# A change to a kernel

A Trainium2 kernel in Tile. Each change is traced through the code before it is run; then its result is given, and at the end why.

## The inputs

From the reference program:

~~~python
kernel_name = 'mk_seq_preln_d1_jaxref_r4_ae8c2d'
_drawn_inputs = setup_inputs
def setup_inputs(seed: int=0):
    np.random.seed(seed)
    _w = jnp.asarray
    def _L0_attn_setup():
        import jax, jax.numpy as jnp
        import numpy as np
        B, N, DIM, H = (2, 512, 256, 16)
        DH = DIM // H
        SCALE = DH ** (-0.5)
        def _rotary_emb(n, d, dtype):
            inv_freq = 1.0 / 10000.0 ** (jnp.arange(0, d, 2, dtype=jnp.float32) / d)
            freqs = jnp.outer(jnp.arange(n, dtype=jnp.float32), inv_freq)
            return jnp.concatenate([freqs, freqs], axis=-1).astype(dtype)
        def _rotate_half(x):
            x1, x2 = jnp.split(x, 2, axis=-1)
            return jnp.concatenate([-x2, x1], axis=-1)
        def _apply_rotary(freqs, t):
            return t * jnp.cos(freqs) + _rotate_half(t) * jnp.sin(freqs)
        key = jax.random.key(seed)
        ks = jax.random.split(key, 4)
        x = jax.random.normal(ks[0], (B, N, DIM), dtype=jnp.float32)
        Wq = jax.random.normal(ks[1], (DIM, DIM), dtype=jnp.float32) * DIM ** (-0.5)
        Wkv = jax.random.normal(ks[2], (DIM, DIM), dtype=jnp.float32) * DIM ** (-0.5)
        Wout = jax.random.normal(ks[3], (DIM, DIM), dtype=jnp.float32) * DIM ** (-0.5)
        bout = jnp.zeros((DIM,), dtype=jnp.float32)
        return {'x': x, 'Wq': Wq, 'Wkv': Wkv, 'Wout': Wout, 'bout': bout}
    _L0_attn_in = _L0_attn_setup()
    def _L0_ffn_setup():
        import jax, jax.numpy as jnp
        import numpy as np
        B, S, D = (4, 1024, 256)
        DD = 4 * D
        N_EXPERTS = 8
        CAPACITY = 1.0
        LN_EPS = 1e-05
        key = jax.random.key(seed)
        ks = jax.random.split(key, 8)
        s1 = 1.0 / np.sqrt(D)
        s2 = 1.0 / np.sqrt(DD)
        return {'x': jax.random.normal(ks[0], (B, S, D), jnp.float32), 'gate_w': jax.random.normal(ks[1], (N_EXPERTS, D), jnp.float32) * 0.02, 'ln_w': jnp.ones((D,), jnp.float32), 'ln_b': jnp.zeros((D,), jnp.float32), 'fc1s': jax.random.normal(ks[2], (N_EXPERTS, DD, D), jnp.float32) * s1, 'b1s': jax.random.normal(ks[3], (N_EXPERTS, DD), jnp.float32) * s1, 'fc2s': jax.random.normal(ks[4], (N_EXPERTS, D, DD), jnp.float32) * s2, 'b2s': jax.random.normal(ks[5], (N_EXPERTS, D), jnp.float32) * s2}
    _L0_ffn_in = _L0_ffn_setup()
    _d = {'L0_attn_x': _L0_attn_in['x'], 'L0_attn_Wq': _L0_attn_in['Wq'], 'L0_attn_Wkv': _L0_attn_in['Wkv'], 'L0_attn_Wout': _L0_attn_in['Wout'], 'L0_attn_bout': _L0_attn_in['bout'], 'L0_ffn_gate_w': _L0_ffn_in['gate_w'], 'L0_ffn_ln_w': _L0_ffn_in['ln_w'], 'L0_ffn_ln_b': _L0_ffn_in['ln_b'], 'L0_ffn_fc1s': _L0_ffn_in['fc1s'], 'L0_ffn_b1s': _L0_ffn_in['b1s'], 'L0_ffn_fc2s': _L0_ffn_in['fc2s'], 'L0_ffn_b2s': _L0_ffn_in['b2s']}
    _x0 = _d['L0_attn_x']
    _d['L0_attn_x'] = jax.random.normal(jax.random.fold_in(jax.random.key(seed), 1), (8, 1024, 256), dtype=_x0.dtype)
    del _x0
    return _d
def setup_inputs(seed=0):
    import zlib
    import numpy as np
    out = dict(_drawn_inputs(seed))
    spreads = {'L0_attn_bout': (0.0, 0.1), 'L0_ffn_ln_w': (1.0, 0.6), 'L0_ffn_ln_b': (0.0, 0.8)}
    factors = {'L0_ffn_b1s': 8.0, 'L0_ffn_b2s': 8.0}
    for name, (base, spread) in spreads.items():
        noise = np.random.default_rng([zlib.crc32(name.encode()), seed]).standard_normal(out[name].shape)
        drawn = base * np.exp(spread * noise) if base else spread * noise
        out[name] = jnp.asarray(drawn.astype(out[name].dtype))
    for name, factor in factors.items():
        out[name] = (out[name] * factor).astype(out[name].dtype)
    return out
~~~

## The kernel

This version passes the check below.

~~~python
from contextlib import ExitStack
import concourse.bass as bass
import concourse.tile as tile
from concourse import mybir
from concourse.masks import make_identity
from concourse._compat import with_exitstack
F32 = mybir.dt.float32
F32R = mybir.dt.float32r
BF16 = mybir.dt.bfloat16
I32 = mybir.dt.int32
AF = mybir.ActivationFunctionType
ALU = mybir.AluOpType
AX = mybir.AxisListType
PSUM = bass.MemoryType.PSUM
DRAM = bass.MemoryType.DRAM
P = 128
H = 16
DH = 16
HS = 32
EPS = 1e-5
@with_exitstack
def preln_attention_moe_kernel(
    ctx: ExitStack,
    tc: tile.TileContext,
    x: bass.AP,
    wq: bass.AP,
    wkv: bass.AP,
    wout: bass.AP,
    bout: bass.AP,
    gate_t: bass.AP,
    ln_w: bass.AP,
    ln_b: bass.AP,
    fc1_t: bass.AP,
    b1_t: bass.AP,
    fc2_t: bass.AP,
    b2: bass.AP,
    cos_t: bass.AP,
    sin_t: bass.AP,
    out: bass.AP,
):
    nc = tc.nc
    B, N, D = x.shape
    E = gate_t.shape[1]
    FF = fc1_t.shape[2]
    T = N // P
    DC = D // P
    FC = FF // P
    NT = B * T
    K = B * N // E
    KT = K // P
    ROW = D + E
    NG = H // 4
    QW = 512
    assert DC == 2 and T == 8 and N == 2 * QW and K % (4 * P) == 0 and KT <= 8
    const = ctx.enter_context(tc.tile_pool(name="const", bufs=1))
    dram = ctx.enter_context(tc.tile_pool(name="scratch", bufs=1, space=DRAM))
    rows_d = dram.tile([B * N, ROW], F32, name="rows_d")
    out_rows = out.rearrange("b n d -> (b n) d")
    ident = const.tile([P, P], F32, name="ident")
    make_identity(nc, ident)
    mhalf = const.tile([P, T], F32, name="mhalf")
    nc.gpsimd.memset(mhalf, -0.5)
    scores = const.tile([P, E, NT], F32, name="scores")
    with ExitStack() as actx:
        wts = actx.enter_context(tc.tile_pool(name="wts", bufs=1))
        side = actx.enter_context(tc.tile_pool(name="side", bufs=2))
        one = actx.enter_context(tc.tile_pool(name="one", bufs=1))
        kq = actx.enter_context(tc.tile_pool(name="kq", bufs=3))
        prob = actx.enter_context(tc.tile_pool(name="prob", bufs=6))
        small = actx.enter_context(tc.tile_pool(name="small", bufs=2))
        ps_e = actx.enter_context(tc.tile_pool(name="ps_e", bufs=2, space=PSUM))
        ps_m = actx.enter_context(tc.tile_pool(name="ps_m", bufs=4, space=PSUM))
        actx.enter_context(tc.manual_schedule())
        T2 = T // 2
        LEAD = 13
        xt_first = side.tile([P, T2, D], F32, tag="x", name="x_0_0")
        nc.sync.dma_start(xt_first, x[0, 0:QW, :].rearrange("(t p) d -> p t d", p=P))
        wqkv = wts.tile([P, DC, 2, D], F32, name="wqkv")
        nc.scalar.dma_start(wqkv[:, :, 0, :], wq.rearrange("(c p) d -> p c d", p=P))
        nc.scalar.dma_start(wqkv[:, :, 1, :], wkv.rearrange("(c p) d -> p c d", p=P))
        cos = wts.tile([P, T, DH // 2], F32, name="cos")
        nc.sync.dma_start(cos, cos_t.rearrange("(t p) d -> p t d", p=P))
        sin = wts.tile([P, T, 2, DH // 2], F32, name="sin")
        nc.sync.dma_start(
            sin.rearrange("p t a d -> p t (a d)"), sin_t.rearrange("(t p) d -> p t d", p=P)
        )
        wo = wts.tile([P, DC, D], F32, name="wo")
        gate = wts.tile([P, DC, HS], F32, name="gate")
        bo = wts.tile([P, D], F32, name="bo")
        VS = DH + 1
        v_bufs = []
        for i in range(2):
            t_ = wts.tile([P, T, H * VS + HS - VS], F32, name=f"v{i}")
            (nc.vector if i == 0 else nc.gpsimd).memset(t_, 1.0)
            v_bufs.append(t_)
        blank = wts.tile([P, 2, QW], F32, name="blank")
        nc.vector.memset(blank, 0.0)
        top_bufs = []
        for i in range(2):
            t_ = wts.tile([P, 2, QW], F32R, name=f"top{i}")
            nc.vector.tensor_copy(t_, blank)
            top_bufs.append(t_)
        ones_f = wts.tile([P, P], F32, name="ones_f")
        nc.vector.memset(ones_f, 1.0)
        ones_r = wts.tile([P, P], F32R, name="ones_r")
        nc.vector.tensor_copy(ones_r, ones_f)
        def load_late_weights():
            nc.sync.dma_start(wo, wout.rearrange("(c p) d -> p c d", p=P))
            nc.gpsimd.memset(gate, 0.0)
            nc.sync.dma_start(gate[:, :, 0:E], gate_t.rearrange("(c p) e -> p c e", p=P))
            nc.sync.dma_start(bo, bout.to_broadcast([P, D]))
        halves, outs, grp = {}, {}, {}
        class Task:
            def __init__(self, gen, after=None):
                self.gen, self.after, self.ready, self.kind = gen, after, -(10**6), "s"
            def advance(self, now):
                got = next(self.gen, None)
                if got is None:
                    self.kind = None
                    if self.after is not None:
                        self.after()
                elif isinstance(got, int):
                    self.ready, self.kind = now + got, "s"
                else:
                    self.kind = got
        def row_stats(src, tag):
            mv = small.tile([P, T2, 2], F32, tag=f"mv_{tag}", name=f"mv_{tag}")
            for t in range(T2):
                if t % 2 == 0:
                    yield "s"
                st = small.tile([P, nc.vector.BN_STATS_DIM], F32, tag="bnst", name="bnst", bufs=4)
                nc.vector.bn_stats(st, src[:, t, :])
                nc.vector.bn_aggr(mv[:, t, :], st)
            ve = small.tile([P, T2], F32, tag=f"ve_{tag}", name=f"ve_{tag}")
            nc.gpsimd.tensor_scalar(ve, mv[:, :, 1], EPS, None, ALU.add)
            rstd = small.tile([P, T2], F32, tag=f"rs_{tag}", name=f"rs_{tag}")
            nc.gpsimd.tensor_tensor(rstd, ve, mhalf[:, 0:T2], ALU.pow)
            return mv, rstd
        def scaled(eng, dst, src, stats):
            mv, rstd = stats
            for t in range(T2):
                eng.tensor_scalar(
                    dst[:, t, :], src[:, t, :], mv[:, t, 0:1], rstd[:, t : t + 1],
                    ALU.subtract, ALU.mult,
                )
        def transposed(src):
            pt = ps_m.tile([P, QW], F32, tag="m", name="ps_t")
            for t in range(T2):
                nc.tensor.transpose(pt[:, t * P : (t + 1) * P], src(t), ident)
            return pt
        def rotate(b, t, pp, qk):
            hd = DH // 2
            first = b == 0
            eng = nc.vector if first else nc.gpsimd
            if first:
                pe = side.tile([P, 2 * D], F32, tag="pe", name="pe")
                raw = pp
            else:
                pe = side.tile([P, 2 * D], F32, tag="pe", name="pe")
                nc.scalar.copy(pe, pp)
                raw = pe
            v4 = raw.rearrange("p (h a d) -> p h a d", a=2, d=hd)
            u = side.tile([P, 2 * H, DH], F32, tag="u", name="u")
            for a in range(2):
                s3 = sin[:, t, a, :].unsqueeze(1).to_broadcast([P, 2 * H, hd])
                eng.tensor_tensor(u[:, :, a * hd : (a + 1) * hd], v4[:, :, 1 - a, :], s3, ALU.mult)
            c4 = cos[:, t, :].unsqueeze(1).unsqueeze(1).to_broadcast([P, 2 * H, 2, hd])
            eng.tensor_tensor(pe.rearrange("p (h a d) -> p h a d", a=2, d=hd), v4, c4, ALU.mult)
            nc.gpsimd.tensor_tensor(
                qk.rearrange("p a d -> p (a d)"), pe, u.rearrange("p h d -> p (h d)"), ALU.add
            )
            kd = v_bufs[b % 2][:, t, 0 : H * VS].rearrange("p (h d) -> p h d", d=VS)[:, :, 0:DH]
            nc.gpsimd.tensor_copy(kd, qk[:, 1, :].rearrange("p (h d) -> p h d", d=DH))
        def split_halves(b, hf, c, s, pt):
            q_d, k_d = halves[b]
            hi = side.tile([P, QW], F32R, tag="hi", name="hi")
            lo = side.tile([P, QW], F32R, tag="lo", name="lo")
            if b == 0:
                nc.scalar.copy(hi, pt)
                nc.vector.tensor_tensor(lo, pt, hi.bitcast(F32), ALU.subtract)
            else:
                full = side.tile([P, QW], F32, tag="full", name="full")
                nc.scalar.copy(full, pt)
                nc.gpsimd.tensor_copy(hi, full)
                nc.gpsimd.tensor_tensor(lo, full, hi.bitcast(F32), ALU.subtract)
            rows = slice(c * P, (c + 1) * P)
            for part, src_t in enumerate((hi, lo)):
                if s == 0:
                    dst = q_d[hf, rows, 2 * part : 2 * part + 2, :]
                else:
                    dst = k_d[rows, part::2, hf * QW : (hf + 1) * QW]
                nc.sync.dma_start(dst, src_t.bitcast(F32).unsqueeze(1).to_broadcast([P, 2, QW]))
        def load_x(b, hf):
            xt = side.tile([P, T2, D], F32, tag="x", name=f"x_{b}_{hf}")
            nc.sync.dma_start(
                xt, x[b, hf * QW : (hf + 1) * QW, :].rearrange("(t p) d -> p t d", p=P)
            )
            return xt
        def prologue(b):
            q_d = dram.tile([2, D, 4, QW], F32, tag="q_d", name=f"q_d{b}", bufs=2)
            k_d = dram.tile([D, 4, N], F32, tag="k_d", name=f"k_d{b}", bufs=2)
            halves[b] = (q_d, k_d)
            if b == 0:
                xts = [xt_first, load_x(b, 1)]
            else:
                xts = [load_x(b, hf) for hf in range(2)]
                yield 2
            qks = []
            for hf in range(2):
                stats = yield from row_stats(xts[hf], "a")
                xn = one.tile([P, T2, D], F32, tag="n", name=f"xn_{b}_{hf}")
                scaled(nc.vector if b == 0 else nc.gpsimd, xn, xts[hf], stats)
                yield 3
                yield "x"
                xnT = one.tile([P, DC, QW], F32, tag="T", name=f"xnT_{b}_{hf}")
                for c in range(DC):
                    pt = transposed(lambda t: xn[:, t, c * P : (c + 1) * P])
                    nc.scalar.copy(xnT[:, c, :], pt)
                qk = side.tile([P, T2, 2, D], F32, tag="qk", name=f"qk_{b}_{hf}")
                qks.append(qk)
                for j in range(T2):
                    yield "x"
                    pp = ps_m.tile([P, QW], F32, tag="m", name="ps_p")
                    for c in range(DC):
                        nc.tensor.matmul(
                            pp,
                            lhsT=xnT[:, c, j * P : (j + 1) * P],
                            rhs=wqkv[:, c].rearrange("p a d -> p (a d)"),
                            start=(c == 0),
                            stop=(c == DC - 1),
                        )
                    rotate(b, T2 * hf + j, pp, qk[:, j])
            for hf in range(2):
                if hf == 1:
                    yield 2
                for c in range(DC):
                    yield "x"
                    for s in range(2):
                        pt = transposed(lambda j: qks[hf][:, j, s, c * P : (c + 1) * P])
                        split_halves(b, hf, c, s, pt)
        def load_keys(i):
            b, g = divmod(i, NG)
            k = kq.tile([P, 2, N], F32R, tag="k", name=f"k_{i}")
            for pair in range(2):
                d0 = DH * (4 * g + 2 * pair)
                nc.sync.dma_start(
                    k.bitcast(F32)[:, pair, :],
                    halves[b][1][d0 : d0 + 2 * DH].rearrange("d j n -> (d j) n"),
                )
            grp[i] = {"k": k, "q": []}
        def load_queries(i, hf):
            b, g = divmod(i, NG)
            q = kq.tile([P, 2, QW], F32R, tag="q", name=f"q_{i}_{hf}", bufs=4)
            for pair in range(2):
                d0 = DH * (4 * g + 2 * pair)
                nc.sync.dma_start(
                    q.bitcast(F32)[:, pair, :],
                    halves[b][0][hf, d0 : d0 + 2 * DH].rearrange("d j n -> (d j) n"),
                )
            grp[i]["q"].append(q)
        def row_max(i, step, h):
            t, kh = divmod(step, 2)
            k, q = grp[i]["k"], grp[i]["q"][t // T2]
            if step % T == 0 and h == 0:
                grp[i]["nm"] = small.tile([P, 2, 4, T2], F32, tag="nm", name="nm")
            pt = ps_m.tile([P, QW], F32, tag="m", name="ps_x")
            r, j = 64 * (h % 2), t % T2
            nc.tensor.matmul(
                pt,
                lhsT=q[r : r + 64, h // 2, j * P : (j + 1) * P],
                rhs=k[r : r + 64, h // 2, kh * QW : (kh + 1) * QW],
                start=True,
                stop=True,
            )
            nc.vector.tensor_reduce(
                grp[i]["nm"][:, kh, h, j : j + 1], pt, AX.X, ALU.max, negate=True
            )
        def lay_max(i, hf):
            nm = grp[i]["nm"]
            both = small.tile([P, 4, T2], F32, tag="both", name="both")
            nc.vector.tensor_tensor(both, nm[:, 0], nm[:, 1], ALU.min)
            parts = small.tile([P, 4, 2, T2], F32R, tag="parts", name="parts")
            nc.vector.tensor_copy(parts[:, :, 0, :], both)
            nc.vector.tensor_tensor(
                parts[:, :, 1, :], both, parts[:, :, 0, :].bitcast(F32), ALU.subtract
            )
            yield "y"
            pt = ps_m.tile([P, QW], F32, tag="m", name="ps_l")
            nc.tensor.transpose(
                pt[0 : 8 * T2, 0:P],
                parts.bitcast(F32).rearrange("p h s t -> p (h s t)"),
                ident,
            )
            rows = small.tile([8 * T2, P], F32, tag="mrows", name="mrows")
            nc.scalar.copy(rows, pt[0 : 8 * T2, 0:P])
            top = top_bufs[hf]
            for h in range(4):
                for part in range(2):
                    r = 64 * (h % 2) + part
                    nc.sync.dma_start(
                        top.bitcast(F32)[r : r + 1, h // 2, :],
                        rows[T2 * (2 * h + part) : T2 * (2 * h + part + 1), :],
                    )
        def score_pass(i, half, kt, h, last, pt):
            k, q = grp[i]["k"], grp[i]["q"][half]
            r, pair = 64 * (h % 2), h // 2
            nc.tensor.matmul(
                pt[:, h % 2, :],
                lhsT=ones_r[r : r + 64, :]
                if last
                else k[r : r + 64, pair, kt * P : (kt + 1) * P],
                rhs=(top_bufs[half] if last else q)[r : r + 64, pair, :],
                start=not last,
                stop=last,
            )
        def step_pair(pair, max_job, exp_job):
            e0, e1 = 2 * pair, 2 * pair + 1
            if exp_job is None:
                for h in (e0, e1):
                    row_max(*max_job, h)
                return None
            pt = ps_e.tile([P, 2, QW], F32, tag="e", name="ps_s")
            if max_job is not None:
                row_max(*max_job, e0)
            score_pass(*exp_job, e1, False, pt)
            score_pass(*exp_job, e0, False, pt)
            score_pass(*exp_job, e1, True, pt)
            score_pass(*exp_job, e0, True, pt)
            e = prob.tile([P, 2, QW], F32, tag="e", name="e")
            nc.scalar.activation(
                e.rearrange("p h q -> p (h q)"),
                pt.rearrange("p h q -> p (h q)"),
                AF.Exp,
                scale=DH**-0.5,
            )
            if max_job is not None:
                row_max(*max_job, e1)
            return e
        def weigh_values(i, half, chunk):
            b, g = divmod(i, NG)
            pa = ps_m.tile([P, QW], F32, tag="m", name="ps_av")
            for n, (kt, es) in enumerate(chunk):
                for h in range(4):
                    c = VS * (4 * g + h)
                    nc.tensor.matmul(
                        pa[HS * h : HS * (h + 1), :],
                        lhsT=v_bufs[b % 2][:, kt, c : c + HS],
                        rhs=es[h // 2][:, h % 2, :],
                        start=(n == 0),
                        stop=(n == len(chunk) - 1),
                    )
            if chunk[0][0] == 0:
                grp[i]["av"] = small.tile([P, QW], F32, tag="av", name="av")
                nc.scalar.copy(grp[i]["av"], pa)
            else:
                av = grp[i]["av"]
                part = small.tile([P, QW], F32, tag="avp", name="avp", bufs=3)
                nc.scalar.copy(part, pa)
                nc.gpsimd.tensor_tensor(av, av, part, ALU.add)
                if chunk[-1][0] == T - 1:
                    urgent.append(Task(divide(i, half, av)))
        def divide(i, half, av):
            b, g = divmod(i, NG)
            yield 2
            yield "x"
            pt = ps_m.tile([P, T2, 4, HS], F32, tag="m", name="ps_d")
            for t in range(T2):
                nc.tensor.transpose(
                    pt[:, t].rearrange("p h d -> p (h d)"), av[:, t * P : (t + 1) * P], ident
                )
            if b not in outs:
                outs[b] = side.tile([P, T, D], F32, tag="ao", name=f"ao_{b}")
            rden = small.tile([P, T2, 4, 1], F32, tag="rden", name="rden")
            nc.vector.reciprocal(rden, pt[:, :, :, DH : DH + 1])
            dst = outs[b][:, T2 * half : T2 * (half + 1), 4 * g * DH : 4 * (g + 1) * DH]
            nc.vector.tensor_tensor(
                dst.rearrange("p t (h d) -> p t h d", h=4),
                pt[:, :, :, 0:DH],
                rden.to_broadcast([P, T2, 4, DH]),
                ALU.mult,
            )
            finished[(i, half)] = True
        finished = {}
        def epilogue(b, hf):
            ao = outs[b]
            tok = slice(hf * QW, (hf + 1) * QW)
            xt = one.tile([P, T2, D], F32, tag="xr", name=f"xr_{b}_{hf}")
            nc.sync.dma_start(xt, x[b, tok, :].rearrange("(t p) d -> p t d", p=P))
            nc.gpsimd.tensor_tensor(
                xt, xt, bo.unsqueeze(1).to_broadcast([P, T2, D]), ALU.add
            )
            yield "x"
            aoT = one.tile([P, DC, QW], F32, tag="aoT", name=f"aoT_{b}_{hf}")
            for c in range(DC):
                pt = transposed(lambda t: ao[:, T2 * hf + t, c * P : (c + 1) * P])
                nc.scalar.copy(aoT[:, c, :], pt)
            for t2 in range(T2 // 2):
                yield "x"
                po = ps_m.tile([P, 2, D], F32, tag="m", name="ps_o")
                for j in range(2):
                    t = 2 * t2 + j
                    for c in range(DC):
                        nc.tensor.matmul(
                            po[:, j, :],
                            lhsT=aoT[:, c, t * P : (t + 1) * P],
                            rhs=wo[:, c, :],
                            start=(c == 0),
                            stop=(c == DC - 1),
                        )
                sl = xt[:, 2 * t2 : 2 * t2 + 2, :]
                nc.vector.tensor_tensor(sl, po, sl, ALU.add)
            stats = yield from row_stats(xt, "b")
            xf = one.tile([P, T2, D], F32, tag="xf", name=f"xf_{b}_{hf}")
            scaled(nc.gpsimd, xf, xt, stats)
            nc.gpsimd.tensor_tensor(xt, xt, xf, ALU.add)
            nc.sync.dma_start(out[b, tok, :].rearrange("(t p) d -> p t d", p=P), xt)
            yield 2
            stats = yield from row_stats(xf, "c")
            rows = side.tile([P, T2, ROW], F32, tag="rows", name=f"rows_{b}_{hf}")
            scaled(nc.gpsimd, rows[:, :, 0:D], xf, stats)
            yield "x"
            xfT = one.tile([P, DC, QW], F32, tag="aoT", name=f"xfT_{b}_{hf}")
            for c in range(DC):
                pt = transposed(lambda t: xf[:, t, c * P : (c + 1) * P])
                nc.scalar.copy(xfT[:, c, :], pt)
            yield "y"
            pg = ps_m.tile([P, QW], F32, tag="m", name="ps_g")
            for c in range(DC):
                for t in range(T2):
                    nc.tensor.matmul(
                        pg[HS * t : HS * (t + 1), 0:P],
                        lhsT=gate[:, c, :],
                        rhs=xfT[:, c, t * P : (t + 1) * P],
                        start=(c == 0),
                        stop=(c == DC - 1),
                    )
            lg = small.tile([P, P], F32, tag="lg", name="lg")
            nc.scalar.copy(lg, pg[:, 0:P])
            yield "y"
            pl = ps_m.tile([P, QW], F32, tag="m", name="ps_gt")
            nc.tensor.transpose(pl[:, 0:P], lg, ident)
            pl = pl[:, 0:P].rearrange("p (t e) -> p t e", t=T2)[:, :, 0:E]
            lm = small.tile([P, T2], F32, tag="lm", name="lm")
            nc.vector.tensor_reduce(lm, pl, AX.X, ALU.max)
            z = small.tile([P, T2, E], F32, tag="z", name="z")
            nc.vector.tensor_tensor(
                z, pl, lm.unsqueeze(2).to_broadcast([P, T2, E]), ALU.subtract
            )
            nc.scalar.activation(z, z, AF.Exp)
            yield "s"
            sm = small.tile([P, T2], F32, tag="sm", name="sm")
            nc.vector.tensor_reduce(sm, z, AX.X, ALU.add)
            rs = small.tile([P, T2], F32, tag="rsm", name="rsm")
            nc.vector.reciprocal(rs, sm)
            sc = rows[:, :, D:ROW]
            nc.vector.tensor_tensor(sc, z, rs.unsqueeze(2).to_broadcast([P, T2, E]), ALU.mult)
            t0 = b * T + hf * T2
            nc.gpsimd.tensor_copy(scores[:, :, t0 : t0 + T2].rearrange("p e t -> p t e"), sc)
            nc.sync.dma_start(
                rows_d[t0 * P : (t0 + T2) * P, :].rearrange("(t p) d -> p t d", p=P), rows
            )
        urgent, starts, ends = [], [], []
        n_steps = B * NG * 2 * T
        ready = {}
        def run_pieces(s, heavy, light=True):
            for tasks in (urgent, starts, ends):
                first = tasks is not urgent
                for task in list(tasks)[: 1 if first else None]:
                    if task.ready > s or task.kind == "x" and heavy < 1:
                        continue
                    if task.kind == "y" and not light:
                        continue
                    if task.kind == "x":
                        heavy -= 1
                    task.advance(s)
                    if task.kind is None:
                        tasks.remove(task)
        def finish(tasks):
            while tasks:
                task = tasks[0]
                task.advance(0)
                if task.kind is None:
                    tasks.remove(task)
        def mark_ready(b):
            def mark():
                ready[b] = True
            return mark
        loads = []
        for i in range(B * NG):
            loads.append((16 * (i - 2) if i > 2 else -(10**6), i // NG, load_keys, (i,)))
            for hf in range(2):
                n = 2 * i + hf
                loads.append((8 * (n - 3) if n > 3 else -(10**6), i // NG, load_queries, (i, hf)))
        def run_loads(s):
            while loads and loads[0][0] <= s and ready.get(loads[0][1]):
                _, _, fn, args = loads.pop(0)
                fn(*args)
        starts.append(Task(prologue(0), mark_ready(0)))
        finish(starts)
        run_loads(-(10**6))
        load_late_weights()
        before = []
        for s in range(-LEAD, n_steps + 1):
            i, step = divmod(s, 2 * T)
            b, g = divmod(i, NG)
            half, kt = divmod(step, T)
            m = s + LEAD
            mi, mstep = divmod(m, 2 * T)
            with_max, with_exp = m < n_steps, 0 <= s < n_steps
            if with_max and mstep == 0 and mi % NG == 0 and not ready.get(mi // NG):
                finish(starts)
            if s >= 0 and g == 0 and step == 0 and b + 1 < B:
                starts.append(Task(prologue(b + 1), mark_ready(b + 1)))
                while len(ends) > 2:
                    finish(ends[:1])
                    ends.pop(0)
            run_loads(s)
            if with_exp or with_max:
                es = []
                for pair in range(2):
                    es.append(
                        step_pair(
                            pair,
                            (mi, mstep) if with_max else None,
                            (i, half, kt) if with_exp else None,
                        )
                    )
                if with_exp:
                    if s % 2 == 0 and before:
                        weigh_values(*before[0][:2], [c[2] for c in before])
                        before = []
                    before.append((i, half, (kt, es)))
            elif before:
                weigh_values(*before[0][:2], [c[2] for c in before])
            if with_max and mstep % T == T - 1:
                task = Task(lay_max(mi, mstep // T))
                urgent.append(task)
                task.advance(s)
            odd = s % 2 == 1 or not with_max or not with_exp
            run_pieces(s, 1 if odd else 0, odd)
            for hf in range(2):
                if s >= 0 and b < B and finished.pop((NG * b + NG - 1, hf), None):
                    ends.append(Task(epilogue(b, hf)))
                if b > 0 and finished.pop((NG * b - 1, hf), None):
                    ends.append(Task(epilogue(b - 1, hf)))
        finish(urgent)
        for hf in range(2):
            if finished.pop((NG * B - 1, hf), None):
                ends.append(Task(epilogue(B - 1, hf)))
        finish(ends)
    wpool = ctx.enter_context(tc.tile_pool(name="wpool", bufs=2))
    sel = ctx.enter_context(tc.tile_pool(name="sel", bufs=1))
    it = ctx.enter_context(tc.tile_pool(name="it", bufs=2))
    act = ctx.enter_context(tc.tile_pool(name="act", bufs=2))
    hot = ctx.enter_context(tc.tile_pool(name="hot", bufs=2))
    weights = {}
    def load_weights(e):
        w1 = wpool.tile([P, DC, FF], F32, tag="w1", name=f"w1_{e}")
        nc.sync.dma_start(w1, fc1_t[e].rearrange("(c p) f -> p c f", p=P))
        w2 = wpool.tile([P, FC, D], F32, tag="w2", name=f"w2_{e}")
        nc.sync.dma_start(w2, fc2_t[e].rearrange("(c p) d -> p c d", p=P))
        weights[e] = (w1, w2)
    load_weights(0)
    lnw = sel.tile([P, DC], F32, name="lnw")
    nc.scalar.dma_start(lnw, ln_w)
    lnb = sel.tile([P, DC], F32, name="lnb")
    nc.scalar.dma_start(lnb, ln_b)
    b1 = sel.tile([P, E * FC], F32, name="b1")
    nc.scalar.dma_start(b1, b1_t)
    b2b = sel.tile([P, E, D], F32, name="b2b")
    nc.scalar.dma_start(
        b2b.rearrange("p e d -> p (e d)"),
        b2.rearrange("e d -> (e d)").unsqueeze(0).to_broadcast([P, E * D]),
    )
    ones = sel.tile([P, P], F32, name="ones")
    nc.gpsimd.memset(ones, 1.0)
    earlier = sel.tile([P, P], F32, name="earlier")
    nc.gpsimd.affine_select(
        out=earlier, in_=ones, compare_op=ALU.is_gt, fill=0.0, base=0,
        pattern=[[1, P]], channel_multiplier=-1,
    )
    carry = sel.tile([P, 2 * E, NT], F32, name="carry")
    nc.gpsimd.memset(carry, 1.0)
    nc.gpsimd.memset(carry[:, :, 0:1], 0.0)
    lane_i = sel.tile([P, P], I32, name="lane_i")
    nc.gpsimd.iota(lane_i, pattern=[[1, P]], base=0, channel_multiplier=0)
    lane = sel.tile([P, P], BF16, name="lane")
    nc.vector.tensor_copy(lane, lane_i)
    part_i = sel.tile([P, 1], I32, name="part_i")
    nc.gpsimd.iota(part_i, pattern=[[0, 1]], base=0, channel_multiplier=1)
    part = sel.tile([P, 1], F32, name="part")
    nc.vector.tensor_copy(part, part_i)
    with tc.tile_pool(name="ps_sel", bufs=2, space=PSUM) as ps_sel:
        thr = sel.tile([P, E], I32, name="thr")
        nc.vector.memset(thr, 0)
        for bit in range(29, -1, -1):
            cand = it.tile([P, E], I32, tag="cand", name="cand")
            nc.vector.tensor_scalar(cand, thr, 1 << bit, None, ALU.bitwise_or)
            ge = it.tile([P, E, NT], F32, tag="ge", name="ge")
            nc.vector.tensor_tensor(
                ge, scores, cand.bitcast(F32).unsqueeze(2).to_broadcast([P, E, NT]), ALU.is_ge
            )
            cnt = it.tile([P, E], F32, tag="cnt", name="cnt")
            nc.vector.tensor_reduce(cnt, ge, AX.X, ALU.add)
            tot = ps_sel.tile([P, E], F32, tag="tot", name="tot")
            nc.tensor.matmul(tot, lhsT=ones, rhs=cnt, start=True, stop=True)
            keep = it.tile([P, E], I32, tag="keep", name="keep")
            nc.vector.tensor_scalar(
                keep, tot, float(K) - 0.5, float(1 << bit), ALU.is_ge, ALU.mult
            )
            nc.vector.tensor_tensor(thr, thr, keep, ALU.bitwise_or)
        above = sel.tile([P, 2, E, NT], F32, name="above")
        thr_b = thr.bitcast(F32).unsqueeze(2).to_broadcast([P, E, NT])
        nc.vector.tensor_tensor(above[:, 0], scores, thr_b, ALU.is_gt)
        nc.vector.tensor_tensor(above[:, 1], scores, thr_b, ALU.is_equal)
        per_tile = ps_sel.tile([P, 2, E * NT], F32, tag="cum", name="per_tile")
        in_tile = ps_sel.tile([P, 2, E * NT], F32, tag="cum", name="in_tile")
        for s in range(2):
            src = above[:, s].rearrange("p e t -> p (e t)")
            nc.tensor.matmul(per_tile[:, s, :], lhsT=ones, rhs=src, start=True, stop=True)
            nc.tensor.matmul(in_tile[:, s, :], lhsT=earlier, rhs=src, start=True, stop=True)
        pertile = sel.tile([P, 2 * E, NT], F32, name="pertile")
        nc.scalar.copy(
            pertile.rearrange("p r t -> p (r t)"), per_tile.rearrange("p s c -> p (s c)")
        )
        upto = sel.tile([P, 2 * E, NT], F32, name="upto")
        nc.vector.tensor_tensor_scan(
            upto.rearrange("p r t -> p (r t)"),
            carry.rearrange("p r t -> p (r t)"),
            pertile.rearrange("p r t -> p (r t)"),
            0.0,
            ALU.mult,
            ALU.add,
        )
        rank = sel.tile([P, 2 * E, NT], F32, name="rank")
        nc.vector.tensor_tensor(rank, upto, pertile, ALU.subtract)
        rank_f = rank.rearrange("p r t -> p (r t)")
        nc.vector.tensor_tensor(
            rank_f, in_tile.rearrange("p s c -> p (s c)"), rank_f, ALU.add
        )
    n_above = upto[:, 0:E, NT - 1 : NT].to_broadcast([P, E, NT])
    tie_rank = sel.tile([P, E, NT], F32, name="tie_rank")
    nc.vector.tensor_tensor(tie_rank, rank[:, E : 2 * E, :], n_above, ALU.add)
    in_k = sel.tile([P, E, NT], F32, name="in_k")
    nc.vector.tensor_scalar(in_k, tie_rank, float(K) - 0.5, None, ALU.is_lt)
    nc.vector.tensor_tensor(above[:, 1], above[:, 1], in_k, ALU.mult)
    FAR = 64.0 * P
    place = sel.tile([P, E, NT], F32, name="place")
    nc.vector.tensor_scalar(place, rank[:, 0:E, :], FAR, None, ALU.subtract)
    nc.vector.tensor_tensor(place, place, above[:, 0], ALU.mult)
    nc.vector.tensor_scalar(tie_rank, tie_rank, FAR, None, ALU.subtract)
    nc.vector.tensor_tensor(tie_rank, tie_rank, above[:, 1], ALU.mult)
    nc.vector.tensor_tensor(place, place, tie_rank, ALU.add)
    place_i = sel.tile([P, E, NT], I32, name="place_i")
    nc.vector.tensor_scalar(place_i, place, FAR, None, ALU.add)
    part_of = sel.tile([P, 2, E, NT], I32, name="part_of")
    nc.vector.tensor_scalar(part_of[:, 0], place_i, 127, None, ALU.bitwise_and)
    nc.vector.tensor_scalar(part_of[:, 1], place_i, 7, None, ALU.logical_shift_right)
    split = sel.tile([P, 2, E, NT], BF16, name="split")
    nc.vector.tensor_copy(split, part_of)
    ps_t = ctx.enter_context(tc.tile_pool(name="ps_t", bufs=1, space=PSUM))
    ps_h = ctx.enter_context(tc.tile_pool(name="ps_h", bufs=3, space=PSUM))
    ps_o = ctx.enter_context(tc.tile_pool(name="ps_o", bufs=2, space=PSUM))
    ps_i = ctx.enter_context(tc.tile_pool(name="ps_i", bufs=1, space=PSUM))
    def token_list(e):
        low = hot.tile([P, NT, P], BF16, tag="low", name=f"low_{e}")
        nc.vector.tensor_tensor(
            low,
            split[:, 0, e, :].unsqueeze(2).to_broadcast([P, NT, P]),
            lane.unsqueeze(1).to_broadcast([P, NT, P]),
            ALU.is_equal,
        )
        high = hot.tile([P, NT, KT], BF16, tag="high", name=f"high_{e}")
        nc.vector.tensor_tensor(
            high,
            split[:, 1, e, :].unsqueeze(2).to_broadcast([P, NT, KT]),
            lane[:, 0:KT].unsqueeze(1).to_broadcast([P, NT, KT]),
            ALU.is_equal,
        )
        ids = hot.tile([P, NT, 2, KT], BF16, tag="ids", name=f"ids_{e}")
        nc.vector.tensor_scalar(ids[:, :, 0, :], high, part, None, ALU.mult)
        nc.vector.tensor_tensor(
            ids[:, :, 1, :],
            high,
            lane[:, 0:NT].unsqueeze(2).to_broadcast([P, NT, KT]),
            ALU.mult,
        )
        pi = ps_i.tile([P, 2, KT], F32, tag="pi", name="ps_i")
        for t in range(NT):
            nc.tensor.matmul(
                pi.rearrange("p a k -> p (a k)"),
                lhsT=low[:, t, :],
                rhs=ids[:, t].rearrange("p a k -> p (a k)"),
                start=(t == 0),
                stop=(t == NT - 1),
            )
        base = it.tile([P, KT], F32, tag="base", name="base")
        nc.vector.tensor_scalar(base, pi[:, 1, :], float(P), None, ALU.mult)
        idx = it.tile([P, KT], I32, tag="idx", name=f"idx_{e}", bufs=3)
        nc.vector.tensor_tensor(idx, pi[:, 0, :], base, ALU.add)
        return idx
    def gather(e, idx, half):
        g = act.tile([P, 4, ROW], F32, tag="g", name=f"g_{e}_{half}")
        for j in range(4):
            t = 4 * half + j
            nc.gpsimd.indirect_dma_start(
                out=g[:, j, :],
                out_offset=None,
                in_=rows_d[:, :],
                in_offset=bass.IndirectOffsetOnAxis(ap=idx[:, t : t + 1], axis=0),
            )
        return g
    def expert(e, idx, half, g):
        w1, w2 = weights[e]
        pt = ps_t.tile([P, DC, 4, P], F32, tag="pt", name="ps_y")
        for c in range(DC):
            for j in range(4):
                nc.tensor.transpose(pt[:, c, j, :], g[:, j, c * P : (c + 1) * P], ident)
        yT = act.tile([P, DC, 512], F32, tag="yT", name=f"yT_{e}_{half}")
        for c in range(DC):
            nc.vector.tensor_scalar(
                yT[:, c, :],
                pt[:, c].rearrange("p j q -> p (j q)"),
                lnw[:, c : c + 1],
                lnb[:, c : c + 1],
                ALU.mult,
                ALU.add,
            )
        hT = act.tile([P, FC, 512], F32, tag="hT", name=f"hT_{e}_{half}")
        for f in range(FC):
            ph = ps_h.tile([P, 512], F32, tag="ph", name="ps_h")
            for c in range(DC):
                nc.tensor.matmul(
                    ph,
                    lhsT=w1[:, c, f * P : (f + 1) * P],
                    rhs=yT[:, c, :],
                    start=(c == 0),
                    stop=(c == DC - 1),
                )
            nc.scalar.activation(
                hT[:, f, :], ph, AF.Gelu_apprx_tanh, bias=b1[:, e * FC + f : e * FC + f + 1]
            )
        for j in range(4):
            t = 4 * half + j
            po = ps_o.tile([P, D], F32, tag="po", name="ps_o")
            for f in range(FC):
                nc.tensor.matmul(
                    po,
                    lhsT=hT[:, f, j * P : (j + 1) * P],
                    rhs=w2[:, f, :],
                    start=(f == 0),
                    stop=(f == FC - 1),
                )
            o = act.tile([P, D], F32, tag="o", name="o", bufs=4)
            nc.vector.tensor_tensor(o, po, b2b[:, e, :], ALU.add)
            nc.vector.tensor_scalar(o, o, g[:, j, D + e : D + e + 1], None, ALU.mult)
            nc.gpsimd.indirect_dma_start(
                out=out_rows[:, :],
                out_offset=bass.IndirectOffsetOnAxis(ap=idx[:, t : t + 1], axis=0),
                in_=o,
                in_offset=None,
                compute_op=ALU.add,
            )
    n_half = KT // 4
    jobs = [(e, half) for e in range(E) for half in range(n_half)]
    lists = {0: token_list(0)}
    gathered = gather(0, lists[0], 0)
    for n, (e, half) in enumerate(jobs):
        if half == 0 and e + 1 < E:
            load_weights(e + 1)
            lists[e + 1] = token_list(e + 1)
        now = gathered
        if n + 1 < len(jobs):
            e2, half2 = jobs[n + 1]
            gathered = gather(e2, lists[e2], half2)
        expert(e, lists[e], half, now)
def _rotary_tables(n, d):
    import numpy as np
    power = (np.arange(0, d, 2, dtype=np.float32) / np.float32(d)).astype(np.float64)
    inv = np.float32(1.0) / np.power(10000.0, power).astype(np.float32)
    freq = np.outer(np.arange(n, dtype=np.float32), inv).astype(np.float32).astype(np.float64)
    cos, sin = np.cos(freq).astype(np.float32), np.sin(freq).astype(np.float32)
    return cos, np.concatenate([-sin, sin], axis=1)
def kernel(**inputs):
    import numpy as np
    import concourse.bacc as bacc
    from concourse.bass_utils import run_bass_kernel_spmd
    a = {k: np.asarray(v) for k, v in inputs.items()}
    x = a["L0_attn_x"]
    d = x.shape[2]
    n_exp, ff = a["L0_ffn_b1s"].shape
    cos, sin = _rotary_tables(x.shape[1], DH)
    arrays = {
        "x": x,
        "wq": a["L0_attn_Wq"],
        "wkv": a["L0_attn_Wkv"],
        "wout": a["L0_attn_Wout"],
        "bout": a["L0_attn_bout"].reshape(1, d),
        "gate_t": a["L0_ffn_gate_w"].T,
        "ln_w": a["L0_ffn_ln_w"].reshape(d // P, P).T,
        "ln_b": a["L0_ffn_ln_b"].reshape(d // P, P).T,
        "fc1_t": a["L0_ffn_fc1s"].transpose(0, 2, 1),
        "b1_t": a["L0_ffn_b1s"].reshape(n_exp * ff // P, P).T,
        "fc2_t": a["L0_ffn_fc2s"].transpose(0, 2, 1),
        "b2": a["L0_ffn_b2s"],
        "cos_t": cos,
        "sin_t": sin,
    }
    arrays = {f"in_{k}": np.ascontiguousarray(v) for k, v in arrays.items()}
    nc = bacc.Bacc("TRN2", target_bir_lowering=False, num_devices=1)
    args = [
        nc.dram_tensor(k, v.shape, mybir.dt.from_np(v.dtype), kind="ExternalInput").ap()
        for k, v in arrays.items()
    ]
    args.append(nc.dram_tensor("out_0", x.shape, F32, kind="ExternalOutput").ap())
    with tile.TileContext(nc) as tc:
        preln_attention_moe_kernel(tc, *args)
    r = run_bass_kernel_spmd(nc, [arrays], core_ids=[0])
    return r.results[0]["out_0"]
~~~

## The check

Each version is built for the chip and then run in the instruction-level simulator with its race detector on. The run must end, and the outputs must be finite and agree with the reference within bounds. A version can fail by a data race, a semaphore race, a deadlock, NaN or inf, wrong values, a read of memory that it has not written, or a refusal by the build. The simulator fills memory that was never written with NaN and refuses most reads of bytes that still belong to an earlier tile. Tile gives a tile its slot at its first write; tiles of one tag take their slots in the order in which the code first writes them, while other ready work may be reordered; a deadlock over slots is found when the kernel is built.

## Change 1, to the kernel above

~~~diff
--- before.py
+++ after.py
@@ -93,7 +93,7 @@
             t_ = wts.tile([P, T, H * VS + HS - VS], F32, name=f"v{i}")
             (nc.vector if i == 0 else nc.gpsimd).memset(t_, 1.0)
             v_bufs.append(t_)
-        blank = wts.tile([P, 2, QW], F32, name="blank")
+        blank = prob.tile([P, 2, QW], F32, tag="e", name="blank")
         nc.vector.memset(blank, 0.0)
         top_bufs = []
         for i in range(2):
@@ -111,14 +111,17 @@
             nc.sync.dma_start(bo, bout.to_broadcast([P, D]))
         halves, outs, grp = {}, {}, {}
         class Task:
-            def __init__(self, gen, after=None):
-                self.gen, self.after, self.ready, self.kind = gen, after, -(10**6), "s"
+            def __init__(self, gen, after=None, batch=None):
+                self.gen, self.after, self.batch = gen, after, batch
+                self.ready, self.kind = -(10**6), "s"
             def advance(self, now):
                 got = next(self.gen, None)
                 if got is None:
                     self.kind = None
                     if self.after is not None:
                         self.after()
+                elif isinstance(got, tuple):
+                    self.ready, self.kind = got[0], "s"
                 elif isinstance(got, int):
                     self.ready, self.kind = now + got, "s"
                 else:
@@ -205,20 +208,30 @@
             else:
                 xts = [load_x(b, hf) for hf in range(2)]
                 yield 2
-            qks = []
+            qks, xns = [], []
+            def normalised(hf):
+                stats = yield from row_stats(xts[hf], "a")
+                xn = side.tile([P, T2, D], F32, tag="n", name=f"xn_{b}_{hf}")
+                scaled(nc.vector if b == 0 else nc.gpsimd, xn, xts[hf], stats)
+                xns.append(xn)
+            yield from normalised(0)
+            yield 3
             for hf in range(2):
-                stats = yield from row_stats(xts[hf], "a")
-                xn = one.tile([P, T2, D], F32, tag="n", name=f"xn_{b}_{hf}")
-                scaled(nc.vector if b == 0 else nc.gpsimd, xn, xts[hf], stats)
-                yield 3
                 yield "x"
                 xnT = one.tile([P, DC, QW], F32, tag="T", name=f"xnT_{b}_{hf}")
                 for c in range(DC):
-                    pt = transposed(lambda t: xn[:, t, c * P : (c + 1) * P])
+                    pt = transposed(lambda t: xns[hf][:, t, c * P : (c + 1) * P])
                     nc.scalar.copy(xnT[:, c, :], pt)
                 qk = side.tile([P, T2, 2, D], F32, tag="qk", name=f"qk_{b}_{hf}")
                 qks.append(qk)
+                if hf == 0:
+                    yield (2 * T * NG * (b - 1) + 1,)
+                other = normalised(1) if hf == 0 else None
                 for j in range(T2):
+                    if other is not None:
+                        kind = next(other, None)
+                        if kind is not None:
+                            yield kind
                     yield "x"
                     pp = ps_m.tile([P, QW], F32, tag="m", name="ps_p")
                     for c in range(DC):
@@ -362,7 +375,7 @@
         def divide(i, half, av):
             b, g = divmod(i, NG)
             yield 2
-            yield "x"
+            yield "y"
             pt = ps_m.tile([P, T2, 4, HS], F32, tag="m", name="ps_d")
             for t in range(T2):
                 nc.tensor.transpose(
@@ -509,10 +522,13 @@
             with_max, with_exp = m < n_steps, 0 <= s < n_steps
             if with_max and mstep == 0 and mi % NG == 0 and not ready.get(mi // NG):
                 finish(starts)
-            if s >= 0 and g == 0 and step == 0 and b + 1 < B:
-                starts.append(Task(prologue(b + 1), mark_ready(b + 1)))
-                while len(ends) > 2:
-                    finish(ends[:1])
+            if s == 0 or s > 0 and g == NG - 1 and step == T:
+                nb = b + 1 + (s > 0)
+                if nb < B:
+                    starts.append(Task(prologue(nb), mark_ready(nb)))
+            if s > 0 and g == 0 and step == 0:
+                while ends and ends[0].batch < b - 1:
+                    finish([ends[0]])
                     ends.pop(0)
             run_loads(s)
             if with_exp or with_max:
@@ -540,9 +556,9 @@
             run_pieces(s, 1 if odd else 0, odd)
             for hf in range(2):
                 if s >= 0 and b < B and finished.pop((NG * b + NG - 1, hf), None):
-                    ends.append(Task(epilogue(b, hf)))
+                    ends.append(Task(epilogue(b, hf), batch=b))
                 if b > 0 and finished.pop((NG * b - 1, hf), None):
-                    ends.append(Task(epilogue(b - 1, hf)))
+                    ends.append(Task(epilogue(b - 1, hf), batch=b - 1))
         finish(urgent)
         for hf in range(2):
             if finished.pop((NG * B - 1, hf), None):
~~~

### Trace

1. The hunks, in order.
- H1: `blank` moves from `wts` to `prob`, tag "e" (6 slots, shared with the exp tiles).
- H2: `Task` gains `batch`; a tuple yield sets an absolute `ready` step.
- H3: `xn` moves from `one` to `side` (tag "n", 2 slots). Half 1 is normalised inside half 0's j loop, and a tuple yield follows xnT of half 0.
- H4: `divide` yields "y" in place of "x".
- H5: prologue(1) is appended at s=0, prologue(b+2) at g=3, step=8. The `ends` flush goes by batch.
- H6: epilogue tasks carry `batch`.

2. H1. `blank` is [P,2,512] fp32, 4 KiB, the size of `e`. It is memset, read by two `tensor_copy` into `top_bufs`, and then released. The first `e` is written later in code order, so nothing needs the slot meanwhile. `wts` shrinks by 4 KiB.

3. Space. "n" goes from 4 KiB to 8 KiB (+4) and `blank` gives back 4. The net change is 0 bytes per partition.

4. Is `normalised(1)` exhausted? `row_stats` yields "s" at t=0 and t=2.
- j=0: "s".
- j=1: stats for t=0,1, then "s".
- j=2: stats for t=2,3, rstd, `scaled`, `xns.append`, then StopIteration, so `kind` is None.
- j=3: None.
`xns[1]` exists before hf=1. Tag "n" has 2 slots and 2 tiles per batch, each read by its transposes before the next prologue begins.

5. Loop numbers: NG=4, 64 steps per batch, n_steps=512. Prologue(nb) for nb≥2 is appended at s0=64(nb−2)+56; s=56 gives nb=2 and s=376 gives nb=7. At s=440, nb=8 is refused by `nb < B`. The forced `finish(starts)` for batch nb falls at s=64nb−13: 51, 115, and so on. Prologue(nb−1) is therefore complete at 64(nb−2)+51, before s0, and `starts` holds one task at a time.

6. v_bufs hazard. `rotate` of batch nb writes `v_bufs[nb % 2]`, which batch nb−2 still reads in `weigh_values`. Tile follows code order, so an early write would give wrong values. Let b=nb−1.
- The last chunk of batch b−1 (kt 6,7) is weighed at s=64b, by `if s % 2 == 0 and before`.
- The tuple is `2*T*NG*(nb-1)+1` = 64b+1, and `run_pieces` skips while `task.ready > s`.
- The first `rotate` is thus traced after 64b+1.
- No forced finish falls between s0 and 64b+1, since the next one is at 64b+51.
- For nb=1 ready=1; for nb=0 `finish` ignores it.
The tuple yield closes this.

7. The early part of prologue(2):
- s=56: loads, ready 58.
- 58, 59: the two "s" yields.
- 60: `scaled`, ready 63.
- 63: yields "x".
- 65 (odd): xnT, then the tuple.
The timing lands on 64b+1 in any case. Slots "x" (2) and "T" (1) were last read by the finished prologue. `qk` has 2 slots with readers in the finished prologue. `q_d` and `k_d` of batch nb−2 are last loaded at 8(8b−1−3)=64b−32 for queries and 16(4b−3)=64b−48 for keys. Both come before the split writes.

8. Loads against the forced finish. Keys for i=4nb are due at 64nb−32 but gated on `ready`. `finish(starts)` precedes `run_loads(s)` in the same trip, so k and q exist when `row_max` first needs them at 64nb−13.

9. Shared tags. "bnst" (4 slots) is written and read in adjacent lines. `mv_a`, `ve_a`, `rs_a` have 2 slots, and the half-0 set is consumed by `scaled` before half 1 starts. ps_m tiles in the changed code are written and read within one advance, so none is held over a yield.

10. H4. `divide` is appended at an even step S.
- S: advances to `yield 2`.
- S+2: advances to "y".
- S+3 (odd, light): runs.
It no longer spends `heavy`, so prologue or epilogue "x" pieces can share that step. `av` has 2 slots and a new one is written at S+2, while the one after is at S+10, later than the divide at S+3. Its ps_m tile stays local.

11. "ao" slots, 2 of them. `ao_b` is first written by divide(4b, half 0), appended at 64b+8 and run at 64b+11. It needs `ao_{b−2}` released, so the `ao` reads of both epilogues of b−2 must be traced first. The flush at s=64b runs `while ends and ends[0].batch < b - 1`.
- Epilogue(b−2,0) is appended at 64(b−2)+59 and (b−2,1) at 64(b−1)+3, both before 64b.
- `finish([ends[0]])` removes from a temporary list, and `ends.pop(0)` removes once.
Can `batch` be None there? At s=512, g=0 and step=0, so the flush runs with b=8. `ends` then holds only tasks built with `batch=`; the batch-less append comes after the loop. No TypeError arises.

12. Finishing a task partway: if `ends[0]` is mid-generator, `advance` continues it. A completed task is removed by `run_pieces` and never reaches the flush. Epilogues advance only from `ends[:1]`, so the one-slot tags "xr", "aoT", "xf" see one epilogue at a time.

13. Does an epilogue's piece depend on a prologue tile or the reverse? The tags are disjoint apart from "m" and "bnst", both local. At s=56 to 63, `xn` is held across steps in its own tag. Prologue "x" pieces take `heavy` ahead of `ends`, which only delays epilogues up to the flush. Every first write needing a slot has that slot's readers earlier in code order, so a cycle over slots cannot form.

14. The tail.
- s=512: with_exp is false, and `elif before` weighs the last chunk and appends the divide.
- `finish(urgent)` completes it.
- Epilogue(7,0) was appended at 507 through the first branch.
- (31,1) is popped after the loop.
- For b≥1, key (4b−1,1) is popped at 64b+3 by the second branch with batch b−1.
Each epilogue is created once.

15. Batch 0. `finish` runs through the int, string and tuple yields. `scaled` on VectorE for half 1 now sits between `rotate` calls, with both x tiles loaded up front. Tile places the same-engine waits. No new operand, dtype or engine pairing appears.

16. Weighing. No fault was found. The riskiest access is `rotate`'s copy into `v_bufs[nb % 2]` against batch nb−2's last `weigh_values` at s=64(nb−1). It is closed by `yield (2 * T * NG * (b - 1) + 1,)`. The next riskiest is the "ao" reuse, closed by the batch flush. Space is unchanged in total. The version is expected to pass.

Verdict before the run: it passes the check (chance of passing: 85 in 100).

### Result

The version passed the check. It also gave the right result on a Trainium2 chip.

## Why change 1 passed

A near version deadlocked:

~~~text
DeadlockException: Deadlock detected!
Tile ao_4_11847 (needed by I-11850, InstTensorTensor from kernel.py::388) is waiting for a slot of tag 'ao' of pool 'side' (bufs=2); all of that tag's slots are held by ao_2_6401, ao_3_9087.
Tile ps_x_11886 (needed by I-11887, InstMatmult from kernel.py::280) is waiting for a slot of tag 'm' of pool 'ps_m' (bufs=4); all of that tag's slots are held by ps_d_11842, ps_x_11864, ps_x_11873, ps_x_11877.
Tile q_18_1_12016 (needed by I-12017, InstDMACopy from kernel.py::268) is waiting for a slot of tag 'q' of pool 'kq' (bufs=4); all of that tag's slots are held by q_16_1_10639, q_17_0_10952, q_17_1_11347, q_18_0_11695.
[cut]
~~~

From that version to this one:

~~~diff
--- before.py
+++ after.py
@@ -112,6 +112,7 @@
         halves, outs, grp = {}, {}, {}
         class Task:
-            def __init__(self, gen, after=None):
-                self.gen, self.after, self.ready, self.kind = gen, after, -(10**6), "s"
+            def __init__(self, gen, after=None, batch=None):
+                self.gen, self.after, self.batch = gen, after, batch
+                self.ready, self.kind = -(10**6), "s"
             def advance(self, now):
                 got = next(self.gen, None)
@@ -375,5 +376,5 @@
             b, g = divmod(i, NG)
             yield 2
-            yield "x"
+            yield "y"
             pt = ps_m.tile([P, T2, 4, HS], F32, tag="m", name="ps_d")
             for t in range(T2):
@@ -527,6 +528,6 @@
                     starts.append(Task(prologue(nb), mark_ready(nb)))
             if s > 0 and g == 0 and step == 0:
-                while len(ends) > 2:
-                    finish(ends[:1])
+                while ends and ends[0].batch < b - 1:
+                    finish([ends[0]])
                     ends.pop(0)
             run_loads(s)
@@ -556,7 +557,7 @@
             for hf in range(2):
                 if s >= 0 and b < B and finished.pop((NG * b + NG - 1, hf), None):
-                    ends.append(Task(epilogue(b, hf)))
+                    ends.append(Task(epilogue(b, hf), batch=b))
                 if b > 0 and finished.pop((NG * b - 1, hf), None):
-                    ends.append(Task(epilogue(b - 1, hf)))
+                    ends.append(Task(epilogue(b - 1, hf), batch=b - 1))
         finish(urgent)
         for hf in range(2):
~~~

The tightest spot is tag "ao" in `side` (bufs=2). `divide` first writes `ao_b` at s=64b+11. Tile frees a slot only once all readers of `ao_{b-2}` have run, and those are the `aoT` transposes of both epilogues of batch b−2. The rule comes from the code and the message. `while ends and ends[0].batch < b - 1` would trace to its end at s=64b any epilogue of b−2 still in `ends`; here `run_pieces` has finished both by then, so the readers precede the write.

The near version kept `while len(ends) > 2`. At s=256 `ends` can hold (2,1) and (3,0), which is length 2, so batch 2's second epilogue is not forced. The message fits: `ao_4_11847` waits on slots held by `ao_2_6401` and `ao_3_9087`. The stuck multiply I-11850 likely keeps `ps_d_11842`, three `ps_x` tiles fill the rest of tag "m", and the late epilogue's transposes likely get no "m" slot.

The same length test stands in the original passing kernel. Likely only timing protected it: the epilogues reached their `ao` reads before the divide. In the near version, as in the original, `divide` also spent the single `heavy` piece through `yield "x"`, likely delaying epilogues further. Either fix alone is not run. The present version also gave right results on the chip.

The trace in hindsight. Step 11 named what decided it: `ao_b` is written at 64b+11, after both epilogues of b−2 have been traced to their end. Step 16 ranked this second, though it is what the near version broke.

Step 13 is false in "At s=56 to 63, `xn` is held across steps": by step 7's own count `xn` is written at 60 and read at 65.

Steps 6 and 16 credit the tuple yield. It is a valid bound but never binds: for nb≥2, with b=nb−1 as in step 6, xnT runs at 64b+1, and the first `rotate` follows at 64b+5.

Step 15's same-engine waits rested on builder behaviour; the pass settles that doubt and step 13's slot-cycle doubt.

To carry over. When a hand-interleaved schedule moves tasks earlier or later, check for each tag held across tasks (here "ao", 2 slots) that a line forces the old tile's readers to be traced before the new tile's first write. A test on queue length does not force that where the length it allows can still include one of those readers, as `len(ends) > 2` does here; the test on the batch does.
